# A change to a kernel

A Trainium2 kernel in raw Bass. Each change is traced through the code before it is run; then its result is given, and at the end why.

## The inputs

The reference program's inputs, by name, type and shape:

~~~text
L0_attn_u: float32 [8, 1024, 128]
L0_attn_Win: float32 [128, 128]
L0_attn_b_in: float32 [128]
L0_attn_Wg: float32 [128, 128]
L0_attn_bg: float32 [128]
L0_attn_Wout: float32 [128, 128]
L0_attn_bout: float32 [128]
L0_attn_convw: float32 [128, 3]
L0_attn_convb: float32 [128]
L0_attn_A: float32 [128, 16]
L0_attn_Wb: float32 [128, 16]
L0_attn_bb: float32 [16]
L0_attn_Wc: float32 [128, 16]
L0_attn_bc: float32 [16]
L0_attn_Wdt: float32 [128, 128]
L0_attn_bdt: float32 [128]
L0_ffn_Wg: float32 [8, 128]
L0_ffn_W1: float32 [8, 341, 128]
L0_ffn_W2: float32 [8, 341, 128]
L0_ffn_W3: float32 [8, 128, 341]
~~~

## The kernel

This version passes the check below. Parts that the changes do not touch are left out, as marked.

~~~python
from contextlib import ExitStack
import concourse.bass as bass
from concourse import mybir
F32 = mybir.dt.float32
F32R = mybir.dt.float32r
ALU = mybir.AluOpType
ACT = mybir.ActivationFunctionType
AX = mybir.AxisListType
P = 128
EXP_LN = "natural_log_exp_and_others"
HALF = 512
I32 = mybir.dt.int32
U32 = mybir.dt.uint32
LAG = 4
RING = 4
TWO = 32
PAIR = 2
def wait(eng, sem, value):
    if not isinstance(value, int) or value > 0:
        eng.wait_ge(sem, value)
def build(nc, u, Win, b_in, Wg, bg, Wout, bout, convw, convb, A, Wb, bb, Wc, bc, Wdt, bdt,
          Wgate, W1, W2, W3, out):
    B, T, D = u.shape
    N = A.shape[1]
    NT = T // P
    E, H, _ = W1.shape
    HC = -(-H // P)
    HP = HC * P
    assert E == NT and E * H % 2 == 0
    group_of = [0] * (B - 3) + [1] * 2 + [2]
    G = group_of[-1] + 1
    tokens = [group_of.count(g) * T for g in range(G)]
    region = [t + P for t in tokens]
    first_tile = [E * sum(region[0:g]) // P for g in range(G)]
    tiles = E * sum(region) // P
    slots = [-(-((2 * t + E * (P - 1)) // P) // RING) * RING for t in tokens]
    first_slot = [sum(slots[0:g]) for g in range(G)]
    S = sum(slots)
    scatters = [[16 * 2 * NT * sum(group_of[b] == g for b in range(i, B, 2)) for i in range(2)] for g in range(G)]
    assert D == P and T == 2 * HALF and N == 16
    with ExitStack() as ctx:
        def sb(name, shape, dt=F32):
            return ctx.enter_context(nc.sbuf_tensor(name, shape, dt))
        def ps(name, shape, dt=F32):
            return ctx.enter_context(nc.psum_tensor(name, shape, dt))
        def sem(name):
            return ctx.enter_context(nc.semaphore(name))
        ident = sb("ident", [P, P])
        eps_c = sb("eps_c", [P, 1])
        zeros = sb("zeros", [P, P])
        RB = -(-E * H // P)
        raw = sb("raw", [P, 2 * RB + E * HC, D])
        raw1 = raw[:, 0:RB, :]
        raw2 = raw[:, RB:2 * RB, :]
        raw3 = raw[:, 2 * RB:, :].rearrange("p (e c) h -> p e (c h)", e=E)
        x1_row = [sb(f"x1_row{i}", [P, NT, D]) for i in range(2)]
        place = [sb(f"place{i}", [P, 2, NT], U32) for i in range(2)]
        places = sb("places", [P, 2, B * NT])
        gap = sb("gap", [P, B * NT])
        gate1 = sb("gate1", [P, B * NT])
        gate2 = sb("gate2", [P, B * NT])
        base_from = [sb(f"base_from{g}", [P, E]) for g in range(G)]
        base = [sb(f"base{g}", [P, E]) for g in range(G)]
        pad_place = [sb(f"pad_place{g}", [P, E], U32) for g in range(G)]
        slot_expert = sb("slot_expert", [1, S], I32)
        slot_from = sb("slot_from", [1, S], I32)
        skip = [sb(f"skip{g}", [P, E]) for g in range(G)]
        stats = sb("stats", [P, NT, 6])
        mean = sb("mean", [P, NT])
        dif = sb("dif", [P, NT])
        sq = sb("sq", [P, NT])
        var = sb("var", [P, NT])
        lnv = sb("lnv", [P, NT])
        rstd = sb("rstd", [P, NT])
        own = ctx.enter_context(ExitStack())
        def sb(name, shape, dt=F32):
            return own.enter_context(nc.sbuf_tensor(name, shape, dt))
        win = sb("win", [P, D])
        wg = sb("wg", [P, D])
        wdt = sb("wdt", [P, D])
        wbc = sb("wbc", [P, 4 * N])
        a_dn = sb("a_dn", [P, N])
        b_in_c = sb("b_in_c", [P, 1])
        bg_c = sb("bg_c", [P, 1])
        bdt_c = sb("bdt_c", [P, 1])
        cw = sb("cw", [P, 3])
        cb = sb("cb", [P, 1])
        bbc_c = sb("bbc_c", [4 * N, 1])
        pick = sb("pick", [4 * N, 2 * N, P], F32R)
        u_in = sb("u_in", [P, NT, D])
        u_t = sb("u_t", [P, T])
        x_pad = sb("x_pad", [P, T + 2])
        xs = sb("xs", [P, T])
        dt_abs = sb("dt_abs", [P, T])
        dt_relu = sb("dt_relu", [P, T])
        dt = [sb(f"dt{i}", [P, T]) for i in range(2)]
        dtx = [sb(f"dtx{i}", [P, T]) for i in range(2)]
        bc_val = sb("bc_val", [4 * N, T])
        bc_split = [sb(f"bc_split{i}", [4 * N, T], F32R) for i in range(2)]
        decay = sb("decay", [P, RING, T])
        z = [sb(f"z{i}", [P, T]) for i in range(2)]
# ... lines 102 to 114 left out
        before = sb("before", [P, P])
# ... lines 116 to 132 left out
        SM = max(slots)
# ... lines 134 to 143 left out
        def sb(name, shape, dt=F32):
            return ctx.enter_context(nc.sbuf_tensor(name, shape, dt))
        EH = E * H + 2
# ... lines 147 to 162 left out
        x1_rows = nc.dram_tensor("x1_rows", (B * T, D), F32, kind="Internal").ap()
        x_sorted = nc.dram_tensor("x_sorted", (tiles * P, D), F32, kind="Internal").ap()
        y_sorted = nc.dram_tensor("y_sorted", (S * P, D), F32, kind="Internal").ap()
# ... lines 166 to 178 left out
        place_ready, route_step = sem("place_ready"), sem("route_step")
        scattered = [[sem(f"scattered{g}{i}") for i in range(2)] for g in range(G)]
        padded = [sem(f"padded{g}") for g in range(G)]
        table_step, table_ready = sem("table_step"), sem("table_ready")
# ... lines 183 to 221 left out
        IDENT = 2
        CLEARED = 6
        PICKED = CLEARED + 3
        CONSTANTS = PICKED + 9 + 2 * G
        ROUTE = 21
        TABLE = 16
        MIX = 6
        FIRST = 16 * len(first_loads)
        WEIGHTS = 16 * (len(act_loads) + len(sp_loads))
        block = ctx.enter_context(nc.Block())
        HALVES = [slice(h * HALF, (h + 1) * HALF) for h in range(2)]
        def rows(eng, body):
            body(0, 0, first=True, last=False)
            body(1, 1, first=False, last=False)
            with eng.Fori(0, 2) as pair:
                body(pair * 2 + 2, 0, first=False, last=False)
                body(pair * 2 + 3, 1, first=False, last=False)
            body(6, 0, first=False, last=False)
            body(7, 1, first=False, last=True)
        ROUNDS = 2
        assert (S // RING - 2) % ROUNDS == 0
        def all_slots(eng, slot, begin=lambda first, count: None):
            begin(0, RING + 1)
            for s in range(RING + 1):
                slot(s, s % RING, s // RING, s, first=s == 0, last=False)
            with eng.Fori(0, (S // RING - 2) // ROUNDS) as i:
                begin(i * (ROUNDS * RING) + (RING - 1), ROUNDS * RING + 2)
                for k in range(1, ROUNDS * RING + 1):
                    slot(i * (ROUNDS * RING) + (RING + k), k % RING, i * ROUNDS + (1 + k // RING), k + 1, first=False, last=False)
            begin(S - RING - 1, RING + 1)
            for s in range(S - RING + 1, S):
                slot(s, s % RING, s // RING, s - (S - RING - 1), first=False, last=s == S - 1)
# ... lines 254 to 256 left out
        def prep_part(i, part):
            kind, cols, width, dst = preps[i]
            if kind == 3:
                return w3[:, cols // P:(cols + width) // P, part, :]
            return dst[part][:, cols:cols + width]
        def prep_shape(i, t):
            return t.rearrange("p (k m) -> p k m", m=P) if preps[i][0] == 3 else t
        def prep_bank(i):
            return (ps_b, ps_c)[i % 4 // 2][:, HALVES[i % 2]]
        stages = [range(0, 6), range(6, 9), range(9, 12), range(12, len(preps))]
        HE = H + H % 2
# ... lines 268 to 272 left out
        def group(b):
            return group_of[b] if isinstance(b, int) else 0
        @block.sync
        def _(sp):
# ... lines 277 to 303 left out
            def load_slot(s, r):
                if not isinstance(s, int) or s >= RING:
                    wait(sp, xt_in, s - RING + 1)
                tile = sp.value_load(slot_from[0:1, bass.ds(s, 1)], min_val=0, max_val=tiles - 1)
                sp.dma_start(x_slot[:, r, :], x_sorted[bass.ds(tile * P, P)]).then_inc(xs_loaded[r], 16)
            def group_sorted(g):
                sp.wait_ge(table_ready, g + 1)
                sp.wait_ge(padded[g], 16 * E)
                for i in range(2):
                    if scatters[g][i]:
                        sp.wait_ge(scattered[g][i], scatters[g][i])
            group_sorted(0)
            sp.wait_ge(prep_lo, 1)
# ... lines 317 to 331 left out
                sp.wait_ge(mix_ready, b + 1)
                sp.dma_start(out_v[b], x1[:, b * NT:(b + 1) * NT, :]).then_inc(out_stored, 16)
            sp.wait_ge(out_stored, 16 * B)
        @block.gpsimd
        def _(pool):
            stage = prod[0:4 * N, :, :].rearrange("q a (r m) -> q (a r) m", m=P)
            nc.gpsimd.memset(ident[:], 0.0).then_inc(const_ready, 1)
            pool.wait_ge(const_ready, 1)
            nc.gpsimd.affine_select(out=ident[:], in_=ident[:], compare_op=ALU.not_equal, fill=1.0, base=0,
                                    pattern=[[-1, P]], channel_multiplier=1).then_inc(const_ready, 1)
            nc.gpsimd.memset(x_pad[:], 0.0).then_inc(const_ready, 1)
            nc.gpsimd.memset(bout_v, 0.0).then_inc(const_ready, 1)
            nc.gpsimd.memset(ones[:], 1.0).then_inc(const_ready, 1)
            nc.gpsimd.memset(eps_c[:], 1e-5).then_inc(const_ready, 1)
            pool.wait_ge(const_ready, CLEARED)
            nc.gpsimd.memset(stage, 0.0).then_inc(const_ready, 1)
            for part in range(2):
                pool.wait_ge(const_ready, CLEARED + 1 + part)
                nc.gpsimd.affine_select(out=stage, in_=stage, compare_op=ALU.not_equal, fill=1.0,
                                        base=-2 * N * part, pattern=[[-1, 2 * N], [0, P]],
                                        channel_multiplier=1).then_inc(const_ready, 1)
            nc.gpsimd.memset(before[:], 1.0).then_inc(const_ready, 1)
            pool.wait_ge(const_ready, CLEARED + 4)
            nc.gpsimd.affine_select(out=before[:], in_=before[:], compare_op=ALU.is_gt, fill=0.0, base=0,
                                    pattern=[[1, P]], channel_multiplier=-1).then_inc(const_ready, 1)
            nc.gpsimd.memset(zeros[:], 0.0).then_inc(const_ready, 1)
            nc.gpsimd.memset(running[:, 0:1], 0.0).then_inc(const_ready, 1)
            nc.gpsimd.memset(ones_e[:], 1.0).then_inc(const_ready, 1)
            nc.gpsimd.memset(raw3[:, :, H:HP], 0.0).then_inc(const_ready, 1)
            exact = dict(allow_small_or_imprecise_dtypes=True)
            nc.gpsimd.iota(first_high[:], pattern=[[-1, E], [0, NT]], base=E, channel_multiplier=0, **exact).then_inc(const_ready, 1)
            nc.gpsimd.iota(lane[:], pattern=[[0, 1]], base=0, channel_multiplier=1, **exact).then_inc(const_ready, 1)
            nc.gpsimd.iota(slot_no[:], pattern=[[1, SM]], base=0, channel_multiplier=0, **exact).then_inc(const_ready, 1)
            for g in range(G):
                for t in (base_from[g], base[g]):
                    nc.gpsimd.iota(t[:], pattern=[[region[g], E]], base=first_tile[g] * P, channel_multiplier=0,
                                   **exact).then_inc(const_ready, 1)
            def scatter(b, par, j, choices=(0, 1)):
                for k in choices:
                    nc.gpsimd.indirect_dma_start(x_sorted[:, :], bass.IndirectOffsetOnAxis(place[par][:, k, j:j + 1], 0),
                                                 x1_row[par][:, j, :], None).then_inc(scattered[group(b)][par], 16)
            def pad(g, e):
                if e == 0:
                    pool.wait_ge(table_ready, g + 1)
                nc.gpsimd.indirect_dma_start(x_sorted[:, :], bass.IndirectOffsetOnAxis(pad_place[g][:, e:e + 1], 0),
                                             zeros[:], None).then_inc(padded[g], 16)
            def body(b, par, first, last):
                past = not isinstance(b, int) or b >= 2
                for n in range(N):
                    g = b * N + n
                    if past and n == 0:
                        wait(pool, place_ready, b - 1)
                    if n == 2 and (not isinstance(b, int) or b >= 3):
                        wait(pool, scattered[0][1 - par], (b - 1 - (1 - par)) * (8 * 2 * NT))
                    wait(pool, state_ready, g + 1)
                    wait(pool, c_ready, b * (2 * N) + (2 * n + 2))
                    if first and n == 0:
                        pool.wait_ge(pick_ready, 1)
                    if not first or n >= RING:
                        wait(pool, y_added, g - RING + 1)
                    nc.gpsimd.tensor_tensor(prod[:, n % RING, :], state[:, n % RING, :], c_all[:, n % PAIR, :],
                                            ALU.mult).then_inc(prod_ready, 1)
                    if past:
                        scatter(b - 2, par, n // 2, (n % 2,))
            rows(pool, body)
            for e in range(E):
                pad(0, e)
            for b in (B - 2, B - 1):
                pool.wait_ge(place_ready, b + 1)
                for j in range(NT):
                    scatter(b, b % 2, j)
                for e in range(E):
                    pad(group_of[b], e)
            def find_results():
                step = [0]
                def link(ins):
                    step[0] += 1
                    ins.then_inc(result_step, 1)
                    pool.wait_ge(result_step, step[0])
                pool.wait_ge(table_ready, G)
                for g in range(G):
                    first, n = group_of.index(g) * NT, tokens[g] // P
                    mine = places[:, :, first:first + n]
                    last, unused, total = (y_got[0][:, t:t + 2, 0:n] for t in (0, 2, 4))
                    link(nc.gpsimd.memset(total, 0.0))
                    link(nc.gpsimd.tensor_scalar(last, mine, -float(region[g]), None, ALU.add))
                    for e in range(E - 1):
                        link(nc.gpsimd.tensor_scalar(unused, last, base_from[g][:, e:e + 1], skip[g][:, e:e + 1], ALU.is_ge, ALU.mult))
                        link(nc.gpsimd.tensor_tensor(total, total, unused, ALU.add))
                    link(nc.gpsimd.tensor_scalar(total, total, -float(P), None, ALU.mult))
                    link(nc.gpsimd.tensor_tensor(total, total, mine, ALU.add))
                    nc.gpsimd.tensor_scalar(y_place[:, :, first:first + n], total,
                                            float((first_slot[g] - first_tile[g]) * P), None, ALU.add).then_inc(y_place_ready, 1)
                    pool.wait_ge(y_place_ready, g + 1)
            find_results()
            for b in range(B):
                g = group_of[b]
                if b == 0:
                    pool.wait_ge(y_place_ready, G)
                if g < G - 1 and b == group_of.index(g):
                    pool.wait_ge(ys_ready, first_slot[g] + slots[g] + RING)
                if b == group_of.index(G - 1):
                    for r in range(RING):
                        pool.wait_ge(y_saved[r], 16 * S // RING)
                done = y_sorted[0:(first_slot[g] + slots[g]) * P, :]
                for j in range(b * NT, (b + 1) * NT):
                    for k in range(2):
                        nc.gpsimd.indirect_dma_start(y_got[k][:, j, :], None, done,
                                                     bass.IndirectOffsetOnAxis(y_place[:, k, j:j + 1], 0)).then_inc(y_gathered[b], 16)
        @block.tensor
        def _(pe):
            def transpose_u(b):
                wait(pe, u_loaded, (b + 1) * 16)
                for j in range(NT):
                    ins = nc.tensor.transpose(ps_s[:, j * P:(j + 1) * P], u_in[:, j, :], ident[:])
                ins.then_inc(ut_in, 1)
            def project(dst, lhs, rhs, done, part):
                for h in (0, 1) if part is None else (part,):
                    ins = nc.tensor.matmul(dst[:, HALVES[h]], lhs, rhs[:, HALVES[h]], start=True, stop=True)
                if part != 0:
                    ins.then_inc(done, 1)
            def project_x(b, part=None):
                wait(pe, ut_ready, b + 1)
                project(ps_s, win[:], u_t, x_in, part)
            def project_z(b, part=None):
                wait(pe, xpad_ready, b + 1)
                project(ps_s, wg[:], u_t, z_in, part)
            def project_dt(b, part=None):
                wait(pe, xs_ready, b + 1)
                wait(pe, z_ready, b + 1)
                project(ps_s, wdt[:], xs, dt_in, part)
            def project_bc(b, part=None):
                wait(pe, dtabs_ready, b + 1)
                wait(pe, dtrelu_ready, b + 1)
                project(ps_s[0:4 * N], wbc[:], xs, bc_in, part)
            def project_out(b, part=None):
                wait(pe, yz_ready, (b + 1) * 2)
                for h in (0, 1) if part is None else (part,):
                    nc.tensor.matmul(ps_s[:, HALVES[h]], ones_r[:], bout_r[:], start=True, stop=True)
                    for j in range(h * NT // 2, (h + 1) * NT // 2):
                        ins = nc.tensor.matmul(ps_s[:, j * P:(j + 1) * P], yz[:, j * P:(j + 1) * P], wout[:],
                                               start=False, stop=True, skip_group_check=True)
                if part != 0:
                    ins.then_inc(out_in, 1)
            def add_state(b, n):
                wait(pe, prod_ready, b * N + n + 1)
                for h, s in enumerate(HALVES):
                    if n == 0 and (not isinstance(b, int) or b):
                        wait(pe, yz_ready, (b - 1) * 2 + (h + 1))
                    ins = nc.tensor.matmul(ps_y[:, s], ident[:], prod[:, n % RING, s], start=n == 0, stop=n == N - 1)
                ins.then_inc(y_added, 1)
            def broadcast_b(b, par, n):
                if n == 0:
                    wait(pe, bchi_ready, b + 1)
                    wait(pe, bclo_ready, b + 1)
                for h, s in enumerate(HALVES):
                    if not isinstance(b, int) or b * N + n >= 1:
                        wait(pe, drive_ready, b * (2 * N) + (2 * n + h - 1))
                    nc.tensor.matmul(ps_b[:, s], pick[:, n, :], bc_split[par][:, s], start=True, stop=True).then_inc(bB_ready, 1)
            def broadcast_c(b, par, n):
                for h, s in enumerate(HALVES):
                    if not isinstance(b, int) or b * N + n >= 1:
                        wait(pe, c_ready, b * (2 * N) + (2 * n + h - 1))
                    nc.tensor.matmul(ps_c[:, s], pick[:, N + n, :], bc_split[par][:, s], start=True, stop=True).then_inc(bC_ready, 1)
            def transpose_x1(b, par):
                wait(pe, x1_ready, b + 1)
                for j in range(NT):
                    ins = nc.tensor.transpose(ps_s[:, j * P:(j + 1) * P], x1_row[par][:, j, :], ident[:])
                ins.then_inc(x1t_in, 1)
            def route_logits(b):
                wait(pe, x1t_ready, b + 1)
                for j in range(NT):
                    ins = nc.tensor.matmul(ps_s[:, j * E:(j + 1) * E], x1_t[:, j * P:(j + 1) * P], wgate_t[:],
                                           start=True, stop=True)
                ins.then_inc(logit_in, 1)
            def rank_tokens(b):
                wait(pe, count_ready, b + 1)
                nc.tensor.matmul(ps_s[:, 0:E], before[:], count[:], start=True, stop=True)
                nc.tensor.matmul(ps_s[:, E:2 * E], ones[:], count[:], start=True, stop=True).then_inc(rank_in, 1)
# ... lines 511 to 604 left out
            def load_experts(first, count):
                if not isinstance(first, int):
                    pe.wait_ge(table_ready, G)
                expert[:] = nc.values_load_multi_w_load_instructions(
                    slot_expert[0:1, bass.ds(first, count)], [mybir.EngineType.PE], min_val=0, max_val=E - 1,
                    skip_runtime_bounds_check_because="tables() takes an expert below E or the first")[1]
            def three(dst, a_hi, a_lo, b_hi, b_lo, start=True, stop=True):
                nc.tensor.matmul(dst, a_hi, b_hi, start=start, stop=False)
                nc.tensor.matmul(dst, a_hi, b_lo, start=False, stop=False)
                return nc.tensor.matmul(dst, a_lo, b_hi, start=False, stop=stop)
            def turn_x(s, r, turn):
                wait(pe, xs_loaded[r], (turn + 1) * 16)
                nc.tensor.transpose(ps_xt, x_slot[:, r, :], ident[:]).then_inc(xt_in, 1)
            def hidden_one(s, p, e):
                wait(pe, xlo_ready, s + 1)
                wait(pe, silu_ready, s)
                cut = bass.ds(e * H, H + H % 2)
                three(ps_h1, x_hi[:, p, :], x_lo[:, p, :], w1[0][:, cut], w1[1][:, cut]).then_inc(h1_in, 1)
            def hidden_two(s, p, e):
                cut = bass.ds(e * H, H + H % 2)
                three(ps_h2, x_hi[:, p, :], x_lo[:, p, :], w2[0][:, cut], w2[1][:, cut]).then_inc(h2_in, 1)
            def turn_hidden(s, p):
                wait(pe, hid_ready, s + 1)
                for c in range(HC):
                    ins = nc.tensor.transpose(ps_ht[p][:, c * P:(c + 1) * P], hid[:, p, c * P:(c + 1) * P], ident[:])
                ins.then_inc(ht_in, 1)
            def out_rows(s, p, e):
                wait(pe, htlo_ready, s + 1)
                wait(pe, ys_ready, s)
                chunk = lambda c, both: w3.rearrange("p k i m -> p (k i m)")[:, bass.ds(e * (2 * HP) + 2 * P * c, P * (1 + both))]
                for c in range(HC):
                    nc.tensor.matmul(ps_yo, hid_hi[:, p, c * P:(c + 1) * P], chunk(c, True), start=c == 0, stop=c == HC - 1)
                for c in range(HC):
                    ins = nc.tensor.matmul(ps_yo[:, 0:D], hid_lo[:, p, c * P:(c + 1) * P], chunk(c, False), start=False,
                                           stop=c == HC - 1, skip_group_check=True)
                ins.then_inc(yo_in, 1)
# ... lines 641 to 643 left out
            def slot(s, r, turn, at, first, last):
                hidden_one(s, r % 2, expert[at])
                if not first:
                    turn_hidden(s - 1, (r - 1) % 2)
                if not last:
                    turn_x(s + 1, (r + 1) % RING, turn + (r + 1) // RING)
                hidden_two(s, r % 2, expert[at])
                if not isinstance(s, int) or s >= 2:
                    out_rows(s - 2, r % 2, expert[at - 2])
# ... lines 653 to 657 left out
        def _(act):
            def evacuate_u(b):
                wait(act, ut_in, b + 1)
                wait(act, z_in, b)
                nc.scalar.copy(u_t[:], ps_s[:]).then_inc(ut_ready, 1)
            def evacuate_x(b):
                wait(act, x_in, b + 1)
                wait(act, conv_ready, b)
                nc.scalar.activation(x_pad[:, 1:T + 1], ps_s[:], ACT.Identity, bias=b_in_c[:]).then_inc(xpad_ready, 1)
            def silu_z(b, par):
                wait(act, z_in, b + 1)
                wait(act, yz_ready, (b - 1) * 2)
                nc.scalar.activation(z[par][:], ps_s[:], ACT.Silu, bias=bg_c[:]).then_inc(z_ready, 1)
            def silu_x(b):
                wait(act, conv_ready, b + 1)
                nc.scalar.activation(xs[:], xs[:], ACT.Silu).then_inc(xs_ready, 1)
                act.preload_act_table_set(EXP_LN)
            def abs_dt(b):
                wait(act, dt_in, b + 1)
                wait(act, dt_ready, b)
                nc.scalar.activation(dt_abs[:], ps_s[:], ACT.Abs, bias=bdt_c[:]).then_inc(dtabs_ready, 1)
            def relu_dt(b):
                wait(act, dt_ready, b)
                nc.scalar.activation(dt_relu[:], ps_s[:], ACT.Relu, bias=bdt_c[:]).then_inc(dtrelu_ready, 1)
            def exp_dt(b):
                wait(act, dtabs_ready, b + 1)
                nc.scalar.activation(dt_abs[:], dt_abs[:], ACT.Exp, scale=-1.0).then_inc(dtexp_ready, 1)
            def ln_dt(b):
                wait(act, dtexp_ready, b + 1)
                nc.scalar.activation(dt_abs[:], dt_abs[:], ACT.Ln, bias=1.0).then_inc(dtln_ready, 1)
            def evacuate_bc(b):
                wait(act, bc_in, b + 1)
                wait(act, bclo_ready, b)
                nc.scalar.activation(bc_val[:], ps_s[0:4 * N, :], ACT.Identity, bias=bbc_c[:]).then_inc(bcval_ready, 1)
            def round_bc(b, par):
                wait(act, bcval_ready, b + 1)
                wait(act, bC_ready, (b - 1) * (2 * N))
                nc.scalar.copy(bc_split[par][:], bc_val[:]).then_inc(bchi_ready, 1)
            def decay_of(b, par, n):
                g = b * N + n
                if n == 0:
                    wait(act, dt_ready, b + 1)
                if not isinstance(g, int) or g >= RING:
                    wait(act, state_ready, g - RING + 1)
                nc.scalar.activation(decay[:, n % RING, :], dt[par][:], ACT.Exp, scale=a_dn[:, n:n + 1]).then_inc(decay_ready, 1)
            def row_ln(b):
                wait(act, agg_part, 3 * b + 3)
                nc.scalar.activation(lnv[:], var[:], ACT.Ln, bias=eps_c[:], scale=1.0 / P).then_inc(lnv_ready, 1)
            def row_rstd(b):
                wait(act, lnv_ready, b + 1)
                nc.scalar.activation(rstd[:], lnv[:], ACT.Exp, scale=-0.5).then_inc(rstd_ready, 1)
            def evacuate_x1(b):
                wait(act, x1t_in, b + 1)
                wait(act, logit_in, b)
                nc.scalar.copy(x1_t[:], ps_s[:]).then_inc(x1t_ready, 1)
# ... lines 713 to 758 left out
                            silu_x(b + 1)
                        if n == 8:
                            abs_dt(b + 1)
                            relu_dt(b + 1)
                        if n == 9:
                            evacuate_bc(b + 1)
                            exp_dt(b + 1)
                            ln_dt(b + 1)
                        if n == 10:
                            round_bc(b + 1, 1 - par)
            rows(act, body)
            def round_weights(pieces):
                for i in pieces:
                    act.wait_ge(prep_in, i + 1)
                    width = preps[i][2]
                    nc.scalar.copy(prep_part(i, 0), prep_shape(i, prep_bank(i)[:, 0:width])).then_inc(prep_hi, 1)
            act.wait_ge(state_ready, B * N)
            round_weights(stages[0])
            round_weights(stages[1])
            row_ln(B - 1)
            row_rstd(B - 1)
            round_weights(stages[2])
            evacuate_x1(B - 1)
            round_weights(stages[3])
            def round_x(s, p):
                wait(act, xt_in, s + 1)
                nc.scalar.copy(x_hi[:, p, :], ps_xt).then_inc(xhi_ready, 1)
            def silu_hidden(s, p):
                wait(act, h1_in, s + 1)
                nc.scalar.activation(act1[:, p, :], ps_h1[:, 0:H], ACT.Silu).then_inc(silu_ready, 1)
            def round_hidden(s, p):
                wait(act, ht_in, s + 1)
                nc.scalar.copy(hid_hi[:, p, :], ps_ht[p]).then_inc(hthi_ready, 1)
            def save_slot(s, r):
                wait(act, ys_ready, s + 1)
                act.dma_start(y_sorted[bass.ds(s * P, P)], y_slot[:, r, :]).then_inc(y_saved[r], 16)
            act.preload_act_table(ACT.Silu)
            round_x(0, 0)
            def slot(s, r, turn, at, first, last):
                silu_hidden(s, r % 2)
                if not last:
                    round_x(s + 1, (r + 1) % 2)
                if not first:
                    round_hidden(s - 1, (r - 1) % 2)
                if not isinstance(s, int) or s >= 3:
                    save_slot(s - 3, (r - 3) % RING)
            all_slots(act, slot)
            round_hidden(S - 1, (S - 1) % 2)
            for s in (S - 3, S - 2, S - 1):
                save_slot(s, s % RING)
            act.preload_act_table_set(EXP_LN)
            nc.scalar.activation(gate2[:], gap[:], ACT.Exp).then_inc(gate_step, 1)
            def scale_first(b):
                if b == 0:
                    act.wait_ge(gate_step, 3)
                act.wait_ge(y_gathered[b], 16 * 2 * NT)
                for j in range(b * NT, (b + 1) * NT):
                    ins = nc.scalar.activation(y_got[0][:, j, :], y_got[0][:, j, :], ACT.Copy, scale=gate1[:, j:j + 1])
                ins.then_inc(mix_scaled, 1)
            def mix_deviation(b):
                p = b % 2
                act.wait_ge(mix_step, MIX * (b + 1))
                nc.scalar.activation(mix_lnv[:, p, :], mix_var[:, p, :], ACT.Ln, bias=eps_c[:], scale=1.0 / P).then_inc(mix_ln, 1)
                act.wait_ge(mix_ln, b + 1)
                nc.scalar.activation(mix_rs[:, p, :], mix_lnv[:, p, :], ACT.Exp, scale=-0.5).then_inc(mix_rstd, 1)
            def mix_normalise(b):
                act.wait_ge(mix_off_ready, b + 1)
                for j in range(NT):
                    ins = nc.scalar.activation(x1[:, b * NT + j, :], x1[:, b * NT + j, :], ACT.Identity,
                                               bias=mix_off[:, b % 2, j:j + 1], scale=mix_rs[:, b % 2, j:j + 1])
                ins.then_inc(mix_ready, 1)
            for b in range(B):
                scale_first(b)
                if b:
                    mix_normalise(b - 1)
                mix_deviation(b)
            mix_normalise(B - 1)
        @block.vector
        def _(dve):
            def conv(b, part=None):
                if part != 1:
                    conv_two(b)
                if part != 0:
                    conv_last(b)
            def conv_two(b):
                wait(dve, xpad_ready, b + 1)
                wait(dve, dtx_ready, b)
                wait(dve, bc_in, b)
                nc.vector.tensor_scalar(xs[:], x_pad[:, 0:T], cw[:, 0:1], cb[:], ALU.mult, ALU.add).then_inc(conv_part, 1)
                wait(dve, conv_part, 2 * b + 1)
                nc.vector.scalar_tensor_tensor(out=xs[:], in0=x_pad[:, 1:T + 1], scalar=cw[:, 1:2], in1=xs[:],
                                               op0=ALU.mult, op1=ALU.add).then_inc(conv_part, 1)
            def conv_last(b):
                wait(dve, conv_part, 2 * b + 2)
                nc.vector.scalar_tensor_tensor(out=xs[:], in0=x_pad[:, 2:T + 2], scalar=cw[:, 2:3], in1=xs[:],
                                               op0=ALU.mult, op1=ALU.add).then_inc(conv_ready, 1)
            def sum_dt(b, par):
                wait(dve, dtln_ready, b + 1)
                wait(dve, dtrelu_ready, b + 1)
                wait(dve, dtx_ready, b - 1)
                wait(dve, decay_ready, (b - 1) * N)
                nc.vector.tensor_tensor(dt[par][:], dt_relu[:], dt_abs[:], ALU.add).then_inc(dt_ready, 1)
            def mul_dtx(b, par):
                wait(dve, dt_ready, b + 1)
                wait(dve, drive_ready, (b - 1) * (2 * N))
                nc.vector.tensor_tensor(dtx[par][:], dt[par][:], xs[:], ALU.mult).then_inc(dtx_ready, 1)
            def low_bc(b, par):
                wait(dve, bchi_ready, b + 1)
                lo = slice(2 * N, 4 * N)
                nc.vector.tensor_tensor(bc_split[par][lo, :], bc_val[lo, :], bc_split[par][lo, :].bitcast(F32),
                                        ALU.subtract).then_inc(bclo_ready, 1)
            def drive_of(b, par, n):
                g = b * N + n
                if n == 0:
                    wait(dve, dtx_ready, b + 1)
                if not isinstance(g, int) or g >= RING:
                    wait(dve, prod_ready, g - RING + 1)
                for h, s in enumerate(HALVES):
                    wait(dve, bB_ready, b * (2 * N) + (2 * n + h + 1))
                    nc.vector.tensor_tensor(state[:, n % RING, s], dtx[par][:, s], ps_b[:, s], ALU.mult).then_inc(drive_ready, 1)
            def scan(b, n):
                g = b * N + n
                wait(dve, drive_ready, b * (2 * N) + (2 * n + 2))
                wait(dve, decay_ready, g + 1)
                nc.vector.tensor_tensor_scan(state[:, n % RING, :], decay[:, n % RING, :], state[:, n % RING, :], 0.0,
                                             ALU.mult, ALU.add).then_inc(state_ready, 1)
            def gate_y(b, par):
                wait(dve, y_added, (b + 1) * N)
                wait(dve, z_ready, b + 1)
                wait(dve, logit_in, b)
                for s in HALVES:
                    nc.vector.tensor_tensor(yz[:, s], ps_y[:, s], z[par][:, s], ALU.mult).then_inc(yz_ready, 1)
            def residual(b, par):
                wait(dve, out_in, b + 1)
                wait(dve, ures_loaded, (b + 1) * 16)
                nc.vector.tensor_tensor(res[:].rearrange("p n d -> p (n d)"), ps_s[:],
                                        u_res[:].rearrange("p n d -> p (n d)"), ALU.add).then_inc(res_ready, 1)
            def statistics(b):
                wait(dve, res_ready, b + 1)
                for j in range(NT):
                    ins = nc.vector.bn_stats(stats[:, j, :], res[:, j, :])
                ins.then_inc(stats_ready, 1)
            def aggregate(b):
                wait(dve, stats_ready, b + 1)
                nc.vector.tensor_tensor(mean[:], stats[:, :, 1], stats[:, :, 4], ALU.add)
                nc.vector.tensor_tensor(dif[:], stats[:, :, 1], stats[:, :, 4], ALU.subtract)
                nc.vector.tensor_tensor(sq[:], stats[:, :, 2], stats[:, :, 5], ALU.add).then_inc(agg_part, 1)
                wait(dve, agg_part, 3 * b + 1)
                nc.vector.tensor_scalar(mean[:], mean[:], 0.5, None, ALU.mult)
                nc.vector.tensor_tensor(dif[:], dif[:], dif[:], ALU.mult).then_inc(agg_part, 1)
                wait(dve, agg_part, 3 * b + 2)
                nc.vector.scalar_tensor_tensor(out=var[:], in0=dif[:], scalar=P / 4.0, in1=sq[:],
                                               op0=ALU.mult, op1=ALU.add).then_inc(agg_part, 1)
            def normalise(b, par, part=None):
                wait(dve, rstd_ready, b + 1)
                if isinstance(b, int) and b == B - 1:
                    dve.wait_ge(scattered[group_of[b - 2]][par], scatters[group_of[b - 2]][par])
                else:
                    wait(dve, prod_ready, (b + 1) * N + 3)
                for j in range(NT) if part is None else range(part * NT // 2, (part + 1) * NT // 2):
                    ins = nc.vector.tensor_scalar(x1_row[par][:, j, :], res[:, j, :], mean[:, j:j + 1], rstd[:, j:j + 1],
                                                  ALU.subtract, ALU.mult)
                if part != 0:
                    ins.then_inc(x1_ready, 1)
            by_tile = lambda t: t[:].rearrange("p e j -> p j e")
            each_expert = lambda t: t[:].unsqueeze(1).broadcast_to([P, E, NT])
            each_tile = lambda t: t[:].unsqueeze(2).broadcast_to([P, E, NT])
            flat = lambda t: t[:].rearrange("p e j -> p (e j)")
            def choose(b, part=None):
                k = [6 if part == 1 else 0]
                def link(ins):
                    k[0] += 1
                    ins.then_inc(route_step, 1)
                    wait(dve, route_step, b * ROUTE + k[0])
                def pick_top(values, top, dst):
                    link(nc.vector.tensor_reduce(dst[:], by_tile(values), AX.X, ALU.max))
                    link(nc.vector.tensor_tensor(top[:], values[:], each_expert(dst), ALU.is_equal))
                    link(nc.vector.tensor_tensor(top[:], top[:], first_high[:], ALU.mult))
                    link(nc.vector.tensor_reduce(index[:], by_tile(top), AX.X, ALU.max))
                    link(nc.vector.tensor_tensor(top[:], first_high[:], each_expert(index), ALU.is_equal))
                if part != 1:
                    wait(dve, logit_in, b + 1)
                    ins = nc.vector.tensor_copy(logit[:], ps_s[:, 0:E * NT].rearrange("p (j e) -> p e j", e=E))
                    ins.then_inc(logit_ready, 1)
                    wait(dve, logit_ready, b + 1)
                    pick_top(logit, top1, best)
                    link(nc.vector.scalar_tensor_tensor(out=flat(logit2), in0=flat(top1), scalar=-3.0e38, in1=flat(logit),
                                                        op0=ALU.mult, op1=ALU.add))
                if part == 0:
                    return
                pick_top(logit2, top2, best2)
                nc.vector.tensor_tensor(gap[:, bass.ds(b * NT, NT)], best2[:], best[:], ALU.subtract)
                link(nc.vector.tensor_tensor(chosen[:], top1[:], top2[:], ALU.add))
                link(nc.vector.tensor_tensor_scan(running[:, 1:], ones[:, 0:E * NT], flat(chosen), 0.0, ALU.mult, ALU.add))
                nc.vector.tensor_tensor(count[:], running[:, NT::NT], running[:, 0:E * NT:NT], ALU.subtract).then_inc(count_ready, 1)
                assert k[0] == ROUTE - 8
            def locate(b, par):
                g = group(b)
                k = [ROUTE - 8]
                def link(ins):
                    k[0] += 1
                    ins.then_inc(route_step, 1)
                    wait(dve, route_step, b * ROUTE + k[0])
                wait(dve, count_ready, b + 1)
                link(nc.vector.tensor_tensor(offset[:], base[g][:], running[:, 0:E * NT:NT], ALU.subtract))
                wait(dve, rank_in, b + 1)
                link(nc.vector.tensor_tensor(offset[:], offset[:], ps_s[:, 0:E], ALU.add))
                nc.vector.tensor_tensor(base[g][:], base[g][:], ps_s[:, E:2 * E], ALU.add).then_inc(rank_drained, 1)
                link(nc.vector.tensor_tensor(flat(rank), running[:, 1:], flat(chosen), ALU.subtract))
                link(nc.vector.tensor_tensor(rank[:], rank[:], each_tile(offset), ALU.add))
                for i, top in enumerate((top1, top2)):
                    link(nc.vector.tensor_tensor(part[:], top[:], rank[:], ALU.mult))
                    link(nc.vector.tensor_reduce(place_f[:, i, :], by_tile(part), AX.X, ALU.add))
                nc.vector.tensor_copy(place[par][:], place_f[:])
                nc.vector.tensor_copy(places[:, :, bass.ds(b * NT, NT)], place_f[:]).then_inc(place_ready, 1)
                assert k[0] == ROUTE
            def tables(g, part=None):
                n, o, k = slots[g], first_slot[g], [g * TABLE + (0, 7, 11)[part or 0]]
                def link(ins):
                    k[0] += 1
                    ins.then_inc(table_step, 1)
                    dve.wait_ge(table_step, k[0])
                number, one = slot_no[:, 0:n], slice(0, 1)
                by_slot = lambda t: t[one, :].unsqueeze(1).broadcast_to([1, n, E])
                if part in (None, 0):
                    dve.wait_ge(rank_drained, sum(k <= g for k in group_of))
                    link(nc.vector.tensor_tensor(pad_place[g][:], base[g][:], lane[:].broadcast_to([P, E]), ALU.add))
                    link(nc.vector.tensor_tensor(n_tiles[:], base[g][:], base_from[g][:], ALU.subtract))
                    link(nc.vector.tensor_scalar(n_tiles_i[:], n_tiles[:], float(P - 1), None, ALU.add))
                    link(nc.vector.tensor_scalar(n_tiles_i[:], n_tiles_i[:], 7, None, ALU.logical_shift_right))
                    link(nc.vector.tensor_copy(n_tiles[:], n_tiles_i[:]))
                    link(nc.vector.tensor_tensor_scan(done_at[:], ones_e[:], n_tiles[:], 0.0, ALU.mult, ALU.add))
                    link(nc.vector.tensor_scalar(skip[g][:], n_tiles[:], -1.0, float(region[g] // P), ALU.mult, ALU.add))
                if part in (None, 1):
                    link(nc.vector.tensor_tensor(passed[:, 0:n, :], number.unsqueeze(2).broadcast_to([1, n, E]), by_slot(done_at), ALU.is_ge))
                    link(nc.vector.tensor_reduce(t_expert[:, 0:n], passed[:, 0:n, :], AX.X, ALU.add))
                    link(nc.vector.tensor_tensor(passed[:, 0:n, :], passed[:, 0:n, :], by_slot(skip[g]), ALU.mult))
                    link(nc.vector.tensor_reduce(t_tile[:, 0:n], passed[:, 0:n, :], AX.X, ALU.add))
                if part in (None, 2):
                    link(nc.vector.tensor_scalar(t_used[:, 0:n], number, done_at[one, E - 1:E], None, ALU.is_lt))
                    link(nc.vector.tensor_tensor(slot_expert[:, o:o + n], t_expert[:, 0:n], t_used[:, 0:n], ALU.mult))
                    link(nc.vector.scalar_tensor_tensor(out=t_tile[:, 0:n], in0=t_tile[:, 0:n], scalar=float(first_tile[g]), in1=number,
                                                        op0=ALU.add, op1=ALU.add))
                    link(nc.vector.scalar_tensor_tensor(out=t_tile[:, 0:n], in0=t_tile[:, 0:n], scalar=-float(first_tile[g]),
                                                        in1=t_used[:, 0:n], op0=ALU.add, op1=ALU.mult))
                    link(nc.vector.tensor_scalar(slot_from[:, o:o + n], t_tile[:, 0:n], float(first_tile[g]), None, ALU.add))
                    assert k[0] == (g + 1) * TABLE
                    nc.vector.tensor_copy(t_tile[:, 0:1], number[:, 0:1]).then_inc(table_ready, 1)
            dve.wait_ge(first_loaded, FIRST)
            conv(0)
            dve.wait_ge(const_ready, PICKED)
            nc.vector.tensor_copy(pick[:], prod[0:4 * N, :, :].rearrange("q a (r m) -> q (a r) m", m=P)).then_inc(pick_ready, 1)
            dve.wait_ge(w_loaded, WEIGHTS)
            dve.wait_ge(const_ready, CONSTANTS)
            dve.wait_ge(bout_hi, 1)
            nc.vector.tensor_tensor(bout_r[TWO:, :], bout_v[TWO:, :], bout_r[TWO:, :].bitcast(F32), ALU.subtract)
            low_bc(0, 0)
            sum_dt(0, 0)
            mul_dtx(0, 0)
            def body(b, par, first, last):
                for n in range(N):
                    drive_of(b, par, n)
                    if n == LAG and not first:
                        gate_y(b - 1, 1 - par)
                    if n:
                        scan(b, n - 1)
                    elif not first:
                        scan(b - 1, N - 1)
                    if not first:
                        if n == 6:
                            residual(b - 1, 1 - par)
                        if n == 7:
                            statistics(b - 1)
                            aggregate(b - 1)
                        if n == 9:
                            normalise(b - 1, 1 - par)
                        if n == 12:
                            choose(b - 1, 0)
                        if n == 13:
                            choose(b - 1, 1)
                        if n == 15:
                            locate(b - 1, 1 - par)
                    if last and n == 1:
                        tables(0)
                    if not last:
                        if n in (3, 4):
                            conv(b + 1, n - 3)
                        if n == 10:
                            sum_dt(b + 1, 1 - par)
                        if n == 11:
                            low_bc(b + 1, 1 - par)
                        if n == 14:
                            mul_dtx(b + 1, 1 - par)
            rows(dve, body)
            def low_weights(pieces):
                for i in pieces:
                    dve.wait_ge(prep_hi, i + 1)
                    width = preps[i][2]
                    nc.vector.tensor_tensor(prep_part(i, 1), prep_shape(i, prep_bank(i)[:, 0:width]), prep_part(i, 0).bitcast(F32),
                                            ALU.subtract).then_inc(prep_lo, 1)
            scan(B - 1, N - 1)
            low_weights(stages[0])
            gate_y(B - 1, 1)
            tables(1)
            low_weights(stages[1])
            residual(B - 1, 1)
            statistics(B - 1)
            aggregate(B - 1)
            low_weights(stages[2])
            normalise(B - 1, 1)
            for w in w1 + w2:
                nc.vector.memset(w[:, E * H:].bitcast(F32), 0.0)
            nc.vector.memset(hid[:, :, H:HP], 0.0)
            low_weights(stages[3])
            choose(B - 1)
            locate(B - 1, 1)
            def low_x(s, p):
                wait(dve, xhi_ready, s + 1)
                nc.vector.tensor_tensor(x_lo[:, p, :], ps_xt, x_hi[:, p, :].bitcast(F32), ALU.subtract).then_inc(xlo_ready, 1)
            def multiply(s, p):
                wait(dve, silu_ready, s + 1)
                wait(dve, h2_in, s + 1)
                nc.vector.tensor_tensor(hid[:, p, 0:H], act1[:, p, :], ps_h2[:, 0:H], ALU.mult).then_inc(hid_ready, 1)
            def low_hidden(s, p):
                wait(dve, hthi_ready, s + 1)
                nc.vector.tensor_tensor(hid_lo[:, p, :], ps_ht[p], hid_hi[:, p, :].bitcast(F32), ALU.subtract).then_inc(htlo_ready, 1)
            def evacuate_y(s, r, turn):
                wait(dve, yo_in, s + 1)
                wait(dve, y_saved[r], turn * 16)
                nc.vector.tensor_reduce(y_slot[:, r, :], ps_yo.rearrange("p (i d) -> p d i", i=2), AX.X, ALU.add).then_inc(ys_ready, 1)
            low_x(0, 0)
            def slot(s, r, turn, at, first, last):
                if not last:
                    low_x(s + 1, (r + 1) % 2)
                multiply(s, r % 2)
                if isinstance(s, int) and s < 3:
                    tables(G - 1, s)
                if not first:
                    low_hidden(s - 1, (r - 1) % 2)
                if not isinstance(s, int) or s >= 2:
                    evacuate_y(s - 2, (r - 2) % RING, turn - (1 if r < 2 else 0))
            all_slots(dve, slot)
            low_hidden(S - 1, (S - 1) % 2)
            for s in (S - 2, S - 1):
                evacuate_y(s, s % RING, s // RING)
            dve.wait_ge(x1_loaded, 16)
            dve.wait_ge(gate_step, 1)
            nc.vector.tensor_scalar(gate1[:], gate2[:], 1.0, None, ALU.add).then_inc(gate_step, 1)
            dve.wait_ge(gate_step, 2)
            nc.vector.reciprocal(gate1[:], gate1[:]).then_inc(gate_step, 1)
            dve.wait_ge(gate_step, 3)
            nc.vector.tensor_tensor(gate2[:], gate2[:], gate1[:], ALU.mult).then_inc(gate_step, 1)
            dve.wait_ge(gate_step, 4)
            def weigh(b):
                wait(dve, y_gathered[b], 16 * 2 * NT)
                for j in range(b * NT, (b + 1) * NT):
                    ins = nc.vector.scalar_tensor_tensor(out=x1[:, j, :], in0=y_got[1][:, j, :], scalar=gate2[:, j:j + 1],
                                                         in1=x1[:, j, :], op0=ALU.mult, op1=ALU.add)
                ins.then_inc(mix_step, 1)
            def mix(b):
                at, rows_ = MIX * b, slice(b * NT, (b + 1) * NT)
                dve.wait_ge(mix_step, at + 1)
                dve.wait_ge(mix_scaled, b + 1)
                nc.vector.tensor_tensor(x1[:, rows_, :], x1[:, rows_, :], y_got[0][:, rows_, :], ALU.add).then_inc(mix_step, 1)
                dve.wait_ge(mix_step, at + 2)
                for j in range(NT):
                    ins = nc.vector.bn_stats(stats[:, j, :], x1[:, b * NT + j, :])
                ins.then_inc(mix_step, 1)
            def mix_statistics(b):
                at, p = MIX * b + 3, b % 2
                dve.wait_ge(mix_step, at)
                wait(dve, mix_ln, b - 1)
                nc.vector.tensor_tensor(mix_mean[:, p, :], stats[:, :, 1], stats[:, :, 4], ALU.add)
                nc.vector.tensor_tensor(dif[:], stats[:, :, 1], stats[:, :, 4], ALU.subtract)
                nc.vector.tensor_tensor(sq[:], stats[:, :, 2], stats[:, :, 5], ALU.add).then_inc(mix_step, 1)
                dve.wait_ge(mix_step, at + 1)
                nc.vector.tensor_tensor(dif[:], dif[:], dif[:], ALU.mult).then_inc(mix_step, 1)
                dve.wait_ge(mix_step, at + 2)
                nc.vector.scalar_tensor_tensor(out=mix_var[:, p, :], in0=dif[:], scalar=P / 4.0, in1=sq[:],
                                               op0=ALU.mult, op1=ALU.add).then_inc(mix_step, 1)
            def mix_offset(b):
                wait(dve, mix_rstd, b + 1)
                wait(dve, mix_ready, b - 1)
                nc.vector.scalar_tensor_tensor(out=mix_off[:, b % 2, :], in0=mix_mean[:, b % 2, :], scalar=-0.5,
                                               in1=mix_rs[:, b % 2, :], op0=ALU.mult, op1=ALU.mult).then_inc(mix_off_ready, 1)
# ... lines 1144 to 1150 left out
_INS = ['L0_attn_u', 'L0_attn_Win', 'L0_attn_b_in', 'L0_attn_Wg', 'L0_attn_bg', 'L0_attn_Wout', 'L0_attn_bout',
        'L0_attn_convw', 'L0_attn_convb', 'L0_attn_A', 'L0_attn_Wb', 'L0_attn_bb', 'L0_attn_Wc', 'L0_attn_bc',
        'L0_attn_Wdt', 'L0_attn_bdt', 'L0_ffn_Wg', 'L0_ffn_W1', 'L0_ffn_W2', 'L0_ffn_W3']
def kernel(**inputs):
# ... lines 1155 to 1160 left out
    for name in _INS:
        a = _np.ascontiguousarray(inputs[name])
        arrays[f"in_{name}_dram"] = a
        args.append(nc.dram_tensor(f"in_{name}_dram", a.shape, _mybir.dt.from_np(a.dtype), kind="ExternalInput").ap())
    args.append(nc.dram_tensor("out_0_dram", (8, 1024, 128), _mybir.dt.float32, kind="ExternalOutput").ap())
# ... lines 1166 to 1169 left out
~~~

## The check

Each version is built for the chip and then run in the instruction-level simulator with its race detector on. The run must end, and the outputs must be finite and agree with the reference within bounds. A version can fail by a data race, a semaphore race, a deadlock, NaN or inf, wrong values, a read of memory that it has not written, or a refusal by the build. The simulator fills memory that was never written with NaN and refuses most reads of bytes that still belong to an earlier tile.

## Change 1, to the kernel above

~~~diff
--- before.py
+++ after.py
@@ -27,7 +27,7 @@
     HC = -(-H // P)
     HP = HC * P
     assert E == NT and E * H % 2 == 0
-    group_of = [0] * (B - 3) + [1] * 2 + [2]
+    group_of = [0] * (B - 3) + [1] * 3
     G = group_of[-1] + 1
     tokens = [group_of.count(g) * T for g in range(G)]
     region = [t + P for t in tokens]
@@ -400,8 +400,8 @@
                 pool.wait_ge(place_ready, b + 1)
                 for j in range(NT):
                     scatter(b, b % 2, j)
-                for e in range(E):
-                    pad(group_of[b], e)
+            for e in range(E):
+                pad(G - 1, e)
             def find_results():
                 step = [0]
                 def link(ins):
@@ -827,8 +827,10 @@
                     ins = nc.scalar.activation(x1[:, b * NT + j, :], x1[:, b * NT + j, :], ACT.Identity,
                                                bias=mix_off[:, b % 2, j:j + 1], scale=mix_rs[:, b % 2, j:j + 1])
                 ins.then_inc(mix_ready, 1)
+            scale_first(0)
             for b in range(B):
-                scale_first(b)
+                if b + 1 < B:
+                    scale_first(b + 1)
                 if b:
                     mix_normalise(b - 1)
                 mix_deviation(b)
@@ -1059,7 +1061,6 @@
             scan(B - 1, N - 1)
             low_weights(stages[0])
             gate_y(B - 1, 1)
-            tables(1)
             low_weights(stages[1])
             residual(B - 1, 1)
             statistics(B - 1)
~~~

### Trace

1. The hunks, in order.
   - `group_of` goes from `[0]*5+[1]*2+[2]` to `[0]*5+[1]*3`, with B = 8. G, `tokens`, `region`, `first_tile`, `slots`, `first_slot`, S and `scatters` follow, as do the lists of G buffers and semaphores.
   - The Pool tail: the `pad` loop leaves the `b` loop and becomes `pad(G - 1, e)`, touching `padded` and `x_sorted`.
   - The ACT mix: `scale_first` runs one row ahead, touching `y_got[0]`, `y_gathered` and `mix_scaled`.
   - The DVE tail: `tables(1)` is removed, touching `table_step`, `table_ready`, `skip` and `slot_expert`.

2. Numbers. G = 2 and `tokens` = [5120, 3072]. Slots of group 0: (10240 + 1016)//128 = 87, rounded up to 88. Slots of group 1: (6144 + 1016)//128 = 55, rounded up to 56. So S = 144, and `(S // RING - 2) % ROUNDS` is 34 % 2 = 0, so the assert holds. SM stays 88. `CONSTANTS` uses `2 * G`, matching the two iotas per group in `for t in (base_from[g], base[g])`.

3. `scatters[g][i]` is 16·2·8 = 256 times the number of batches of parity i in the group. Group 0: even 0, 2, 4 gives 768; odd 1, 3 gives 512. Group 1: even 6 gives 256; odd 5 and 7 gives 512. Before the change group 1's odd entry counted only batch 5, which gave 256, and batch 7 belonged to group 2.

4. Who waits on these totals? In the Pool body, `wait(pool, scattered[0][1 - par], (b - 1 - (1 - par)) * (8 * 2 * NT))` at b = 7, par = 1 asks `scattered[0][0]` for 6·128 = 768, met by batches 0, 2, 4. At b = 6 it asks `scattered[0][1]` for 4·128 = 512, met by batches 1 and 3. A middle trip, b = 4, asks `scattered[0][1]` for 2·128 = 256, met by batch 1. These close.

5. `normalise` has another: with b == B - 1, `dve.wait_ge(scattered[group_of[b - 2]][par], scatters[group_of[b - 2]][par])`. The call is `normalise(B - 1, 1)`, so b = 7, par = 1, `group_of[5]` = 1. The wait is for `scattered[1][1]` >= 512. Its purpose is that batch 5 has left `x1_row[1]`, which accounts for 256 only. Can the other 256 arrive first?

6. The increments of `scattered[1][1]` come from `scatter(b, par, j)`. Batch 5 is issued in `body(7, 1, ...)` as `scatter(b - 2, par, n // 2, (n % 2,))`: sixteen DMAs of 16, giving 256. Batch 6 increments `scattered[1][0]`. Batch 7 is issued in the Pool tail at `scatter(b, b % 2, j)`, behind `pool.wait_ge(place_ready, b + 1)`, that is `place_ready` >= 8.

7. `place_ready` rises once per `locate`. The eighth is `locate(B - 1, 1)`, which stands on the Vector queue after `normalise(B - 1, 1)`, `low_weights(stages[3])` and `choose(B - 1)`. The Trainium skill, on PSUM, says the VectorE queue is strict FIFO, so `locate` cannot pass the stalled wait. Data dependence says the same: `choose` needs `logit_in` 8, hence `x1_ready` 8 from that `normalise`.

8. Hence a cycle. DVE waits for `scattered[1][1]` = 512 while it stands at 256; Pool waits for `place_ready` = 8 while it stands at 7. `pad(g, e)` increments `padded`, a different semaphore, and no printed line adds to `scattered[1][1]` otherwise.

9. Remaining places. The padding: `pad(G - 1, e)` waits `table_ready` >= 2, then gives 16·E once, matching `group_sorted`. It comes after the stuck wait anyway.

10. Removal of `tables(1)`: group 1 is now filled by `tables(G - 1, s)` at s = 0, 1, 2, with steps 16+0, 16+7, 16+11, consistent with `TABLE` = 16. `rank_drained` is asked for 8, given by all eight `locate` calls. `table_ready` would reach 2. No fault by count; the lines in which SP calls `group_sorted` for the later group are left out.

11. `scale_first(b + 1)` before `mix_normalise(b)`'s predecessor: it waits on `y_gathered`, produced by Pool gathers that wait on `y_saved`, issued earlier by ACT. It writes only its own rows of `y_got[0]`, and `mix` counts `mix_scaled` to b + 1. No new cycle in the printed lines.

12. Forecast: the kernel should stop at the wait in `normalise(B - 1, 1)` on every schedule, because its total now contains the batch that this very instruction prepares. No operand change or earlier unordered access was found that would be met first. A hang is expected.

Verdict before the run: it deadlocks (chance of passing: 2 in 100).

### Result

The version deadlocked.

~~~text
DeadlockException: Deadlock detected!
simulate(): machine quiescent with 52 timeline(s) still parked — deadlock:
  core 0 I-1304: parked on SemWait { wait: SyncWait { sync_type: semaphore, id: 117, ant_name: Some("place_ready"), wait_mode: sem_ge_imm, wait_value: Some(8), wait_reg: None }, receive_overhead_ns: 8 }
  core 0 I-141: parked on SemWait { wait: SyncWait { sync_type: semaphore, id: 205, ant_name: Some("x1_ready"), wait_mode: sem_ge_imm, wait_value: Some(8), wait_reg: None }, receive_overhead_ns: 0 }
  core 0 I-3555: parked on SemWait { wait: SyncWait { sync_type: semaphore, id: 205, ant_name: Some("x1_ready"), wait_mode: sem_ge_imm, wait_value: Some(8), wait_reg: None }, receive_overhead_ns: 29 }
~~~

## Trying a fix

Step 8 found this cycle. The message shows its far side: I-1304 parked on place_ready at 8, I-141 and I-3555 on x1_ready at 8, both downstream of normalise(B - 1, 1), which waits for scattered[1][1] at 512. A repair must ask only for batches up to b - 2, here 256.

~~~diff
--- before.py
+++ after.py
@@ -915,5 +915,6 @@
                 wait(dve, rstd_ready, b + 1)
                 if isinstance(b, int) and b == B - 1:
-                    dve.wait_ge(scattered[group_of[b - 2]][par], scatters[group_of[b - 2]][par])
+                    dve.wait_ge(scattered[group_of[b - 2]][par],
+                                16 * 2 * NT * sum(group_of[c] == group_of[b - 2] for c in range(par, b - 1, 2)))
                 else:
                     wait(dve, prod_ready, (b + 1) * N + 3)
~~~

For b = 7 the range gives batches 1, 3 and 5, of which only 5 is in group 1, so the wait asks for 256. Those increments are issued in the Pool row loop without batch 7. Batch 7's increments come after place_ready 8, so after this wait, and cannot race with it; group_sorted keeps the full 512. The remaining risk is the left-out SP code around group 1, first exercised now; the printed tail counts close, so a pass is likely. Chance of passing: 87 in 100.

The patched version passed the check.

The run confirms that a wait for 256 removes the cycle in the simulator; the patched version was not run on a chip. The patch cures the fault, adds no order beyond batch 5's scatters, and gives up no part of the change. No other printed place needs mending. The hunks passed together, so none is proven alone. The forecast's "left-out SP code around group 1, first exercised now" was a guess at unprinted lines.

## Why change 1 failed

The rule comes from the code: a wait must not require an increment that depends on it. The guard needs only the scatters that read the old contents of `x1_row[1]`. Before the change, batch 7 sat in group 2, so the group total for the odd parity held batch 5 alone and equalled what the guard needs. A chip would hang too (not run), since the semaphore could never reach 512.

The trace in hindsight. The forecast was right, and steps 5 to 8 decided it. Recounted, slots 88 and 56, S = 144, and the totals 768, 512, 256, 512 hold. Step 11 is loose in one place: the gathers of batches 0 to 4 wait for `ys_ready` >= 92, and only from batch 5 on does Pool wait for `y_saved`; its finding of no new cycle stands.

The patched version passed with the moved `pad`, the removed `tables(1)` and the earlier `scale_first` kept, which bears out steps 9 to 11 for the simulator, with the three taken together. Step 10 left the later `group_sorted` call open because its lines are left out; the passing run shows no fault there.

To carry over. When batches are regrouped, recompute every wait that uses a per-group total, and check that the total excludes increments issued only after the waiting instruction has finished.
